# A change to a kernel

A Trainium2 kernel in Tile for eight cores. Each change is traced through the code before it is run; then its result is given, and at the end why.

## The inputs

From the reference program:

~~~python
kernel_name = 'mk_perceiver_d1_seqx_r4_670a15'
~~~

The reference program's inputs, by name, type and shape, before any split over the cores:

~~~text
x: bfloat16 [4, 256, 256]
ctx_1024: bfloat16 [4, 4096, 256]
L0_xattn_w1_w: bfloat16 [256, 256]
L0_xattn_w1_b: bfloat16 [256]
L0_xattn_w2_w: bfloat16 [256, 512]
L0_xattn_w2_b: bfloat16 [256]
L0_attn_q_w: bfloat16 [256, 256]
L0_attn_q_b: bfloat16 [256]
L0_attn_k_w: bfloat16 [256, 256]
L0_attn_k_b: bfloat16 [256]
L0_attn_v_w: bfloat16 [256, 256]
L0_attn_v_b: bfloat16 [256]
L0_attn_o_w: bfloat16 [256, 256]
L0_attn_o_b: bfloat16 [256]
L0_ffn_gate_w: bfloat16 [8, 256]
L0_ffn_wg: bfloat16 [8, 1024, 256]
L0_ffn_wu: bfloat16 [8, 1024, 256]
L0_ffn_wd: bfloat16 [8, 256, 1024]
~~~

## The kernel

This version passes the check below. Parts that the changes do not touch are left out, as marked.

~~~python
import ml_dtypes
import numpy as np
from concourse import bass, mybir
from concourse.replica_groups import get_hbm_peer
BF = mybir.dt.bfloat16
F32 = mybir.dt.float32
I32 = mybir.dt.int32
ACTF = mybir.ActivationFunctionType
OP = mybir.AluOpType
AX = mybir.AxisListType
GROUPS = [list(range(8))]
NEG = -1.0e30
CAP = 64
def input_shard_spec():
    pair = ("core_a", "core_b")
    return {
        "x": (pair, None, None),
        "ctx_1024": (pair, "hbm", None),
    }
def kernel(tc, ins, outs):
    nc = tc.nc
    PE = nc.tensor
    V = nc.vector
    A = nc.scalar
    G = nc.gpsimd
# ... lines 26 to 32 stand in the diff
    ok = (k[None, :] >= q[:, None]) & (k[None, :] <= q[:, None] + 64)
    first = ok & ((blk[:, None] == 1) | (k[None, :] >= 64))
    mask_np = np.where(np.stack([first, ok]), 0.0, NEG).astype(ml_dtypes.bfloat16)
    const_d = nc.inline_tensor(const_np, name="const_tab")
    mask_d = nc.inline_tensor(mask_np, name="mask_tab")
    with (
        tc.tile_pool(name="sb", bufs=1) as sb,
        tc.tile_pool(name="wk", bufs=2) as wk,
        tc.tile_pool(name="pS", bufs=2, space=bass.MemoryType.PSUM) as pS,
        tc.tile_pool(name="pT", bufs=4, space=bass.MemoryType.PSUM) as pT,
    ):
        def T(shape, dt, name):
            return sb.tile(shape, dt, name=name)
        def ps2(name="s"):
            return pS.tile([128, 1024], F32, name=name, tag="s")
        def ps(name="m"):
            return pT.tile([128, 512], F32, name=name, tag="t")
        def pt(name="t"):
            return pT.tile([128, 512], F32, name=name, tag="t")[:].bitcast(BF)
# ... lines 52 to 58 stand in the diff
        A.dma_start(out=cst[:, 0:128], in_=const_d[:, 0:128])
        xin = ins["x"][0]
        nc.sync.dma_start(out=x_bf[:, 0, :], in_=xin[bass.ds(half * 128, 128), :])
        nc.sync.dma_start(out=x_bf[:, 1, :], in_=xin[bass.ds(128 - half * 128, 128), :])
        A.dma_start(out=w1n[:], in_=ins["L0_xattn_w1_w"].rearrange("(n p) d -> p n d", p=128))
        csrc = ins["ctx_1024"][0].rearrange("(n p) d -> p n d", p=128)
        for i in range(4):
            (A if i == 0 else nc.sync).dma_start(out=ctx[:, 4 * i : 4 * i + 4, :], in_=csrc[:, 4 * i : 4 * i + 4, :])
        b1r = T([2, 128], BF, "b1r")
        G.dma_start(out=b1r[:], in_=ins["L0_xattn_w1_b"].rearrange("(n p) -> n p", p=128))
        w2n = T([128, 2, 512], BF, "w2n")
        G.dma_start(out=w2n[:], in_=ins["L0_xattn_w2_w"].rearrange("(n p) d -> p n d", p=128))
        wn = {}
# ... lines 72 to 78 stand in the diff
        wun = T([128, 8, 256], BF, "wun")
        wdn = T([128, 2, 1024], BF, "wdn")
        wsrc = {nm: ins[f"L0_ffn_{nm}"] for nm in ("wg", "wu", "wd")}
        def expert_view(nm, e):
# ... lines 83 to 100 stand in the diff
        tri = cst[:, 128:256]
        iota = cst[:, 256:384]
        ones = T([128, 128], BF, "ones")
        V.memset(ones[:], 1.0)
        one = ones[0:1, :]
        epsb = T([128, 1], F32, "epsb")
        V.memset(epsb[:], 1e-5)
        def tr(dst, src):
            PE.transpose(dst, src, ident[0 : src.shape[0], 0 : src.shape[0]])
        def rstd(src, nm):
            st = wk.tile([128, 6], F32, name="st" + nm)
            mv = wk.tile([128, 2], F32, name="mv" + nm)
            rs = wk.tile([128, 1], F32, name="rs" + nm)
            V.bn_stats(out=st[:], in_=src)
            V.bn_aggr(out=mv[:], in_=st[:])
            A.activation(rs[:], mv[:, 1:2], ACTF.Ln, bias=epsb[:, 0:1])
            A.activation(rs[:], rs[:], ACTF.Exp, scale=-0.5)
            return mv, rs
        def layernorm(src, dst, nm):
            mv, rs = rstd(src, nm)
            V.tensor_scalar(dst, src, mv[:, 0:1], rs[:, 0:1], OP.subtract, OP.mult)
        def wtrans(src, nm, ncol):
            p = pt(nm)
            for dc in range(ncol // 128):
                for oc in range(2):
                    tr(p[:, dc * 256 + oc * 128 : dc * 256 + oc * 128 + 128], src[:, oc, dc * 128 : dc * 128 + 128])
            return p
        h1 = T([128, 2, 256], BF, "h1")
        w1T = T([128, 2, 256], BF, "w1T")
# ... lines 130 to 137 left out
        cv = T([128, 2, 2], F32, "cv")
# ... lines 139 to 141 left out
        zA = T([128, 130], F32, "zA")
        zB = T([128, 128], F32, "zB")
        rA = T([128, 130], F32, "rA")
        rB = T([128, 128], F32, "rB")
        zs = {1: zA[:].bitcast(BF)[:, 0:256], 0: zB[:].bitcast(BF)}
        zr = {0: rA[:].bitcast(BF)[:, 0:256], 1: rB[:].bitcast(BF)}
        w2T = T([128, 4, 256], BF, "w2T")
        base = T([128, 2, 256], BF, "base")
        units = [(1, 0), (1, 1), (0, 0), (0, 1)]
        cps, sps, pr, ptp, prT, ozp, oTt, z0 = {}, {}, {}, {}, {}, {}, {}, {}
        def ctx_mm(i):
            cps[i] = pt("cp")
            for dc in range(2):
                for j in range(4):
                    tr(cps[i][:, dc * 512 + j * 128 : dc * 512 + j * 128 + 128], ctx[:, 4 * i + j, dc * 128 : dc * 128 + 128])
        def ctx_cp(i, dc, op):
            op(ctxT[:, dc, 512 * i : 512 * i + 512], cps[i][:, 512 * dc : 512 * dc + 512])
        def s_mm(u):
            t, kh = units[u]
            sps[u] = ps2()
            for c in range(2):
                for dc in range(2):
                    k0 = 1024 * kh + 512 * c
                    PE.matmul(sps[u][:, 512 * c : 512 * c + 512], lhsT=bfT[:, dc, t * 128 : t * 128 + 128], rhs=ctxT[:, dc, k0 : k0 + 512], start=dc == 0, stop=dc == 1)
        def s_max(u):
            t, kh = units[u]
            V.tensor_reduce(negm[:, t, kh : kh + 1], sps[u][:], AX.X, OP.max, negate=True)
        def s_exp(u, c):
            t, kh = units[u]
            if c == 0:
                pr[u] = wk.tile([128, 8, 128], BF, name="pr")
            A.activation(
                pr[u][:, 4 * c : 4 * c + 4, :].rearrange("p a b -> p (a b)"), sps[u][:, 512 * c : 512 * c + 512], ACTF.Exp,
                bias=negm[:, t, kh : kh + 1], accum_out=ssum[:, t, kh, c : c + 1],
            )
        def stats(t):
            V.tensor_tensor(negM[:, t : t + 1], negm[:, t, 0:1], negm[:, t, 1:2], OP.min)
            A.activation(av[:, t, :], negm[:, t, :], ACTF.Exp, bias=negM[:, t : t + 1], scale=-1.0)
            V.tensor_mul(ssum[:, t], av[:, t, :].unsqueeze(2).to_broadcast([128, 2, 2]), ssum[:, t])
            V.tensor_reduce(stot[:, t : t + 1], ssum[:, t].rearrange("p a b -> p (a b)"), AX.X, OP.add)
            V.reciprocal(rtot[:, t : t + 1], stot[:, t : t + 1])
            V.tensor_scalar_mul(cv[:, t, :], av[:, t, :], rtot[:, t : t + 1])
            A.activation(lse[:, 1 - t : 2 - t], stot[:, t : t + 1], ACTF.Ln)
            V.tensor_sub(zA[:, 129 - t : 130 - t], lse[:, 1 - t : 2 - t], negM[:, t : t + 1])
        def pt_mm(u, c):
            if c == 0:
                ptp[u] = pt("pp")
                prT[u] = wk.tile([128, 8, 128], BF, name="prT")
            for j in range(4 * c, 4 * c + 4):
                tr(ptp[u][:, j * 128 : j * 128 + 128], pr[u][:, j, :])
        def pt_cp(u, c, op):
            op(prT[u][:, 4 * c : 4 * c + 4, :].rearrange("p a b -> p (a b)"), ptp[u][:, 512 * c : 512 * c + 512])
        def o_mm(u):
            t, kh = units[u]
            ozp[u] = ps("oz")
            for dc in range(2):
                for j in range(8):
                    PE.matmul(ozp[u][:, dc * 128 : dc * 128 + 128], lhsT=ctx[:, 8 * kh + j, dc * 128 : dc * 128 + 128], rhs=prT[u][:, j, :], start=j == 0, stop=j == 7)
            oTt[u] = wk.tile([128, 2, 128], BF, name="oT")
        def o_cp(u):
            A.copy(oTt[u][:].rearrange("p a b -> p (a b)"), ozp[u][:, 0:256])
        def z_mm(u):
            for dc in range(2):
                PE.matmul(ozp[u][:, 256:512], lhsT=oTt[u][:, dc, :], rhs=w2T[:, 2 + dc, :], start=dc == 0, stop=dc == 1)
        def z_out(u):
            t, kh = units[u]
            if kh == 0:
                z0[t] = wk.tile([128, 256], F32, name="z0")
                A.mul(z0[t][:], ozp[u][:, 256:512], cv[:, t, 0:1])
            else:
                V.scalar_tensor_tensor(zs[t], ozp[u][:, 256:512], cv[:, t, 1:2], z0[t][:], OP.mult, OP.add)
        def send(dst, src, stream):
            with tc.collective(replica_groups=GROUPS, shared_outs=[dst[:]], sems=1, stream=stream) as cc:
                (recv,) = cc.sems
                for arm in tc.SwitchCoreId(engines=[mybir.EngineType.Pool], n=128):
                    peer = get_hbm_peer(arm.pa)
                    cc.remote_dma(
                        dst[:], src[:], remote_sem=recv, pid=peer.peer_pid,
                        routing_id=peer.peer_routing_id, dma_engine_mask=peer.peer_dma_mask,
                    )
                cc.wait_inc(recv, 16, acquire=[dst[:]])
        def make_base(t):
            p = ps("bs")
            PE.matmul(p[:, 0:256], lhsT=one, rhs=b2r[:], start=True, stop=False)
# ... lines 226 to 231 stand in the diff
            p = wtrans(w1n, "w1p", 256)
            AC(w1T[:].rearrange("p a b -> p (a b)"), p[:, 0:512])
            ctx_mm(0)
            ln = {t: rstd(x_bf[:, t, :], f"a{t}") for t in (1, 0)}
            ctx_cp(0, 0, AC)
            for t in (1, 0):
                V.tensor_scalar(h1[:, t, :], x_bf[:, t, :], ln[t][0][:, 0:1], ln[t][1][:, 0:1], OP.subtract, OP.mult)
            ctx_cp(0, 1, AC)
            ctx_mm(1)
            hp = pt()
            for t in (1, 0):
                for dc in range(2):
                    tr(hp[:, dc * 256 + t * 128 : dc * 256 + t * 128 + 128], h1[:, t, dc * 128 : dc * 128 + 128])
            bp = ps()
            for t in (1, 0):
                tt = slice(t * 128, t * 128 + 128)
                DV(h1T[:, :, tt], hp[:, 0:512].rearrange("p (a b) -> p a b", a=2)[:, :, tt])
                for kc in range(2):
                    for dc in range(2):
                        PE.matmul(bp[:, kc * 256 + t * 128 : kc * 256 + t * 128 + 128], lhsT=w1T[:, dc, kc * 128 : kc * 128 + 128], rhs=h1T[:, dc, tt], start=dc == 0, stop=dc == 1)
                if t == 1:
                    p = pt()
                    tr(p[:, 0:2], b1r[:])
                    DV(b1c[:], p[:, 0:2])
                for kc in range(2):
                    V.tensor_scalar(bfT[:, kc, tt], bp[:, kc * 256 + t * 128 : kc * 256 + t * 128 + 128], b1c[:, kc : kc + 1], 1.0 / 16.0, OP.add, OP.mult)
                if t == 1:
                    ctx_cp(1, 0, AC)
                    ctx_cp(1, 1, AC)
# ... lines 261 to 272 left out
            p = wtrans(w2n, "w2p", 512)
            AC(w2T[:].rearrange("p a b -> p (a b)"), p[:])
            pt_mm(0, 0)
            pt_mm(0, 1)
            pt_cp(0, 0, DV)
            pt_cp(0, 1, DV)
            s_exp(1, 0)
            s_mm(2)
            s_exp(1, 1)
            s_max(2)
            o_mm(0)
            o_cp(0)
            pt_mm(1, 0)
            pt_mm(1, 1)
            pt_cp(1, 0, DV)
            pt_cp(1, 1, DV)
            s_mm(3)
            stats(1)
            s_exp(2, 0)
            s_exp(2, 1)
            z_mm(0)
            z_out(0)
            s_max(3)
            o_mm(1)
            o_cp(1)
            pt_mm(2, 0)
            pt_mm(2, 1)
            pt_cp(2, 0, DV)
            pt_cp(2, 1, DV)
            z_mm(1)
            s_exp(3, 0)
            s_exp(3, 1)
            z_out(1)
            stats(0)
            o_mm(2)
            o_cp(2)
            pt_mm(3, 0)
            pt_mm(3, 1)
            pt_cp(3, 0, DV)
# ... lines 312 to 509 stand in the diff
                xe[:].rearrange("p r c s -> p r (c s)"), xs[:].rearrange("p e c s -> p e (c s)"),
# ... lines 511 to 537 stand in the diff
                pp = ps2("gu")
                pg, pu = pp[:, 0:512], pp[:, 512:1024]
            else:
                pg, pu = ps("g")[:], ps("u")[:]
            for w, dst in ((wgT, pg), (wuT, pu)):
                for hc in range(2):
                    PE.matmul(dst, lhsT=w[:, hc, ic * 128 : ic * 128 + 128], rhs=xe[:, :, hc, :].rearrange("p r (c s) -> p c r s", s=16), start=hc == 0, stop=hc == 1)
            sg = wk.tile([128, 512], BF, name="sg")
            A.activation(sg[:], pg, ACTF.Silu)
            V.tensor_mul(hid[:, ic, :], sg[:], pu)
        ys = T([128, 4, 256], BF, "ys")
        ye = T([128, 4, 256], BF, "ye")
        for c in range(4):
            p = ps()
            for ic in range(8):
                PE.matmul(p[:, 0:256], lhsT=hid[:, ic, 128 * c : 128 * c + 128], rhs=wdT[:, ic, :], start=ic == 0, stop=ic == 7)
            (V.tensor_copy if c % 2 == 0 else A.copy)(ys[:, c, :], p[:, 0:256])
        for k in range(2):
            part = ye[:, 2 * k : 2 * k + 2, :]
            with tc.collective(replica_groups=GROUPS, shared_outs=[part], sems=1, stream=f"ret{k}") as cc:
# ... lines 558 to 596 stand in the diff
        fin = T([128, 256], BF, "fin")
        V.tensor_add(fin[:], p[:, 0:256], x2[:])
        allr = T([128, 8, 256], BF, "allr")
        osrc = outs[0][:, :, :].flatten().rearrange("(r p f) -> p r f", r=8, p=128)
        for k in range(2):
            part = allr[64 * k : 64 * k + 64]
            with tc.collective(replica_groups=GROUPS, shared_outs=[part], sems=1, stream=f"gath{k}") as cc:
                (recv,) = cc.sems
                inc = cc.remote_dma_broadcast_einops(part, fin[64 * k : 64 * k + 64, :], remote_sem=recv, repeat="R p f -> S p R f")
                cc.wait_inc(recv, inc, acquire=[part])
            (nc.sync if k == 0 else A).dma_start(out=osrc[64 * k : 64 * k + 64], in_=part)
~~~

## The check

Each version is built for the chip and then run in the instruction-level simulator with its race detector on. The run must end, and the outputs must be finite and agree with the reference within bounds. A version can fail by a data race, a semaphore race, a deadlock, NaN or inf, wrong values, a read of memory that it has not written, or a refusal by the build. The simulator fills memory that was never written with NaN and refuses most reads of bytes that still belong to an earlier tile. Tile gives a tile its slot at its first write; tiles of one tag take their slots in the order in which the code first writes them, while other ready work may be reordered; a deadlock over slots is found when the kernel is built.

## Change 1, to the kernel above

~~~diff
--- before.py
+++ after.py
@@ -26,7 +26,9 @@
     ident_np = np.eye(128, dtype=np.float32)
     tri_np = np.triu(np.ones((128, 128), np.float32), 1)
     iota_np = np.tile(np.arange(1, 129, dtype=np.float32)[None, :], (128, 1))
-    const_np = np.concatenate([ident_np, tri_np, iota_np], axis=1).astype(ml_dtypes.bfloat16)
+    parity = (np.arange(128) // 16) % 2
+    par_np = np.stack([1 - parity, parity], axis=1).astype(np.float32)
+    const_np = np.concatenate([ident_np, tri_np, iota_np, par_np], axis=1).astype(ml_dtypes.bfloat16)
     q = np.arange(128) % 64
     blk = np.arange(128) // 64
     k = np.arange(128)
@@ -52,7 +54,7 @@
         A.preload_act_table_set("natural_log_exp_and_others")
         pid = nc.sync.partition_id()
         half = pid % 2
-        cst = T([128, 384], BF, "cst")
+        cst = T([128, 386], BF, "cst")
         x_bf = T([128, 2, 256], BF, "x_bf")
         w1n = T([128, 2, 256], BF, "w1n")
         ctx = T([128, 16, 256], BF, "ctx")
@@ -72,7 +74,7 @@
         for nm in ("q", "k", "v", "o"):
             wn[nm] = T([128, 2, 256], BF, "wn_" + nm)
             G.dma_start(out=wn[nm][:], in_=ins[f"L0_attn_{nm}_w"].rearrange("(n p) d -> p n d", p=128))
-        nc.sync.dma_start(out=cst[:, 128:384], in_=const_d[:, 128:384])
+        nc.sync.dma_start(out=cst[:, 128:386], in_=const_d[:, 128:386])
         mask = T([128, 128], BF, "mask")
         nc.sync.dma_start(out=mask[:], in_=mask_d[bass.ds(half, 1), :, :].rearrange("a p k -> (a p) k"))
         wgn = T([128, 8, 256], BF, "wgn")
@@ -83,18 +85,13 @@
             return wsrc[nm][bass.ds(e, 1), :, :].rearrange("a (n p) d -> p (a n) d", p=128)
         for nm, dst in (("wg", wgn), ("wu", wun), ("wd", wdn)):
             nc.sync.dma_start(out=dst[:], in_=expert_view(nm, pid))
-        brow = T([10, 128], BF, "brow")
-        G.memset(brow[:], 0.0)
+        brow = T([6, 128], BF, "brow")
         b2r = T([1, 256], BF, "b2r")
         obr = T([1, 256], BF, "obr")
         gaten = T([8, 256], BF, "gaten")
         G.dma_start(out=b2r[:], in_=ins["L0_xattn_w2_b"].rearrange("(a n) -> a n", a=1))
-        G.dma_start(out=brow[0:2, :], in_=ins["L0_attn_v_b"].rearrange("(n p) -> n p", p=128))
-        for r, nm in ((2, "q"), (6, "k")):
-            G.dma_start(
-                out=brow[r : r + 4, :].rearrange("g (j d) -> g j d", d=32)[:, :, 0:16],
-                in_=ins[f"L0_attn_{nm}_b"].rearrange("(g j d) -> g j d", g=4, d=16),
-            )
+        for r, nm in ((0, "v"), (2, "q"), (4, "k")):
+            G.dma_start(out=brow[r : r + 2, :], in_=ins[f"L0_attn_{nm}_b"].rearrange("(n p) -> n p", p=128))
         G.dma_start(out=obr[:], in_=ins["L0_attn_o_b"].rearrange("(a n) -> a n", a=1))
         G.dma_start(out=gaten[:], in_=ins["L0_ffn_gate_w"][:, :])
         ident = cst[:, 0:128]
@@ -226,6 +223,71 @@
             for dc in range(2):
                 PE.matmul(p[:, 0:256], lhsT=h1T[:, dc, t * 128 : t * 128 + 128], rhs=w2T[:, dc, :], start=False, stop=dc == 1)
             V.tensor_add(base[:, t, :], p[:, 0:256], x_bf[:, t, :])
+        wgT = T([128, 2, 1024], BF, "wgT")
+        wuT = T([128, 2, 1024], BF, "wuT")
+        wdT = T([128, 8, 256], BF, "wdT")
+        wT = {nm: T([128, 2, 256], BF, "wT_" + nm) for nm in ("q", "k", "v", "o")}
+        gT = T([128, 2, 8], BF, "gT")
+        pm = T([128, 2], F32, "pm")
+        bcol = T([128, 6], F32, "bcol")
+        bvb = T([128, 2], BF, "bvb")
+        bq = T([128, 2], F32, "bq")
+        bqm = T([128, 2], F32, "bqm")
+        obr2 = T([1, 256], BF, "obr2")
+        cb = T([128, 2], F32, "cb")
+        wp = T([128, 2], F32, "wp")
+        wo = T([128, 2], F32, "wo")
+        wc = T([128, 1], F32, "wc")
+        pre = T([128, 2, 256], F32, "pre")
+        x1 = T([128, 2, 256], BF, "x1")
+        h2 = T([128, 2, 256], BF, "h2")
+        h2T = T([128, 2, 192], BF, "h2T")
+        QT = T([128, 2, 2, 128], BF, "QT")
+        KT = T([128, 2, 192], BF, "KT")
+        Va = T([128, 2, 16, 32], BF, "Va")
+        G.memset(Va[:], 1.0)
+        nm4 = T([128, 4, 4], BF, "nm4")
+        Pw = T([128, 4, 4, 128], BF, "Pw")
+        PwT = T([128, 16, 128], BF, "PwT")
+        rec = T([128, 16, 1], F32, "rec")
+        att = T([128, 16, 16], BF, "att")
+        attT = T([128, 2, 128], BF, "attT")
+        x2 = T([128, 256], BF, "x2")
+        x2T = T([128, 2, 128], BF, "x2T")
+        h3 = T([128, 256], BF, "h3")
+        top = T([128, 8], F32, "top")
+        sel = T([128, 8], BF, "sel")
+        pos = T([128, 8], F32, "pos")
+        S0 = T([128, 8, CAP], BF, "S0")
+        nv1 = T([128, 1], F32, "nv1")
+        ew = T([128, 8], F32, "ew")
+        den = T([128, 1], F32, "den")
+        wgt = T([128, 8], F32, "wgt")
+        wov = T([128, 8], F32, "wov")
+        cntf = T([1, 1], F32, "cntf")
+        cnti = T([1, 1], I32, "cnti")
+        W0 = T([128, 4, 8, 16], BF, "W0")
+        W0T = T([128, 4, 128], BF, "W0T")
+        xs = T([128, 8, 2, CAP], BF, "xs")
+        xe = T([128, 8, 2, CAP], BF, "xe")
+        gsum = T([8, 1], F32, "gsum")
+        gcen = T([8, 256], BF, "gcen")
+        def weight(nm, op, *args):
+            p = wtrans(wn[nm], "wp", 256)
+            op(wT[nm][:].rearrange("p a b -> p (a b)"), p[:, 0:512], *args)
+        def expert_piece(k, ops=None):
+            expert_part(k, (wgn, wun, wdn), (wgT, wuT, wdT), ops or (A.copy, A.copy))
+        def expert_part(k, raw, dst, ops):
+            p = pt("ep")
+            src, out, m = raw[k // 2], dst[k // 2], k % 2
+            for i in range(8):
+                if k < 4:
+                    tr(p[:, i * 128 : i * 128 + 128], src[:, i, m * 128 : m * 128 + 128])
+                else:
+                    tr(p[:, i * 128 : i * 128 + 128], src[:, i % 2, (4 * m + i // 2) * 128 : (4 * m + i // 2) * 128 + 128])
+            for h in range(2):
+                view = out[:, m, 512 * h : 512 * h + 512] if k < 4 else out[:, 4 * m + 2 * h : 4 * m + 2 * h + 2, :].rearrange("p a b -> p (a b)")
+                ops[h](view, p[:, 512 * h : 512 * h + 512])
         DV, AC = V.tensor_copy, A.copy
         eng = mybir.EngineType
         with tc.manual_schedule(engines={eng.PE, eng.Activation, eng.DVE}):
@@ -312,198 +374,190 @@
             pt_cp(3, 1, DV)
             z_mm(2)
             z_out(2)
+            V.tensor_reduce(gsum[:], gaten[:], AX.X, OP.add)
+            V.tensor_scalar_mul(gsum[:], gsum[:], -1.0 / 256.0)
+            V.tensor_scalar_add(gcen[:], gaten[:], gsum[:, 0:1])
             make_base(0)
             o_mm(3)
+            weight("q", A.mul, 0.25)
             o_cp(3)
             make_base(1)
+            weight("k", A.copy)
+            for t in range(2):
+                V.tensor_sub(cb[:, t : t + 1], zA[:, 129 - t : 130 - t], rA[:, 128 + t : 129 + t])
+            V.tensor_scalar_min(cb[:], cb[:], 80.0)
+            A.activation(cb[:], cb[:], ACTF.Exp)
+            V.tensor_scalar_add(wp[:], cb[:], 1.0)
+            V.reciprocal(wp[:], wp[:])
+            V.tensor_mul(wo[:], wp[:], cb[:])
+            V.tensor_mul(wc[:], wo[:, 0:1], cv[:, 0, 1:2])
+            V.scalar_tensor_tensor(pre[:, 0, :], zr[0], wp[:, 0:1], base[:, 0, :], OP.mult, OP.add)
+            V.scalar_tensor_tensor(pre[:, 0, :], z0[0][:], wo[:, 0:1], pre[:, 0, :], OP.mult, OP.add)
             z_mm(3)
             z_out(3)
+            V.scalar_tensor_tensor(x1[:, 0, :], ozp[3][:, 256:512], wc[:, 0:1], pre[:, 0, :], OP.mult, OP.add)
+            V.scalar_tensor_tensor(pre[:, 1, :], zs[1], wo[:, 1:2], base[:, 1, :], OP.mult, OP.add)
+            weight("v", A.copy)
+            weight("o", A.copy)
+            gp = pt()
+            for dc in range(2):
+                tr(gp[:, dc * 8 : dc * 8 + 8], gcen[:, dc * 128 : dc * 128 + 128])
+            A.copy(gT[:].rearrange("p a b -> p (a b)"), gp[:, 0:16])
+            sw = [ps2("sw") for _ in range(2)]
+            sb_ = [sw[j // 2][:, 512 * (j % 2) : 512 * (j % 2) + 512] for j in range(4)]
+            for j in range(4):
+                PE.matmul(sb_[j], lhsT=ident, rhs=mask[:].unsqueeze(1).to_broadcast([128, 4, 128]), start=True, stop=True)
+            bp = pt()
+            tr(bp[:, 0:6], brow[:])
+            expert_piece(0)
+            ln = {0: rstd(x1[:, 0, :], "b0")}
+            expert_piece(1)
+            V.tensor_copy(pm[:], cst[:, 384:386])
+            V.tensor_copy(bcol[:], bp[:, 0:6])
+            V.tensor_copy(bvb[:], bp[:, 0:2])
+            V.tensor_scalar(h2[:, 0, :], x1[:, 0, :], ln[0][0][:, 0:1], ln[0][1][:, 0:1], OP.subtract, OP.mult)
+            hp = pt()
+            for dc in range(2):
+                tr(hp[:, dc * 256 : dc * 256 + 128], h2[:, 0, dc * 128 : dc * 128 + 128])
+            hv = hp[:, 0:512].rearrange("p (a b) -> p a b", a=2)
+            V.tensor_copy(h2T[:, :, 64:192], hv[:, :, 0:128])
+            V.scalar_tensor_tensor(x1[:, 1, :], zr[1], wp[:, 1:2], pre[:, 1, :], OP.mult, OP.add)
+            ln[1] = rstd(x1[:, 1, :], "b1")
+            V.tensor_scalar_mul(bq[:], bcol[:, 2:4], 0.25)
+            V.tensor_scalar_mul(bqm[:], bq[:], pm[:, 1:2])
+            qp = ps("qp")
+            for c in range(2):
+                for dc in range(2):
+                    PE.matmul(qp[:, c * 128 : c * 128 + 128], lhsT=wT["q"][:, dc, c * 128 : c * 128 + 128], rhs=h2T[:, dc, 64:192], start=dc == 0, stop=dc == 1)
+            V.tensor_scalar(h2[:, 1, :], x1[:, 1, :], ln[1][0][:, 0:1], ln[1][1][:, 0:1], OP.subtract, OP.mult)
+            kp = ps("kp")
+            kv = kp[:, 0:384].rearrange("p (a b) -> p a b", a=2)
+            for c in range(2):
+                for dc in range(2):
+                    PE.matmul(kv[:, c, 64:192], lhsT=wT["k"][:, dc, c * 128 : c * 128 + 128], rhs=h2T[:, dc, 64:192], start=dc == 0, stop=dc == 1)
+            for dc in range(2):
+                tr(hp[:, dc * 256 + 128 : dc * 256 + 256], h2[:, 1, dc * 128 : dc * 128 + 128])
+            V.tensor_copy(h2T[:, :, 0:64], hv[:, :, 192:256])
+            for c in range(2):
+                A.activation(QT[:, c, 1, :], qp[:, c * 128 : c * 128 + 128], ACTF.Identity, bias=bqm[:, c : c + 1], scale=pm[:, 1:2])
+                V.tensor_scalar(QT[:, c, 0, :], qp[:, c * 128 : c * 128 + 128], bq[:, c : c + 1], pm[:, 0:1], OP.add, OP.mult)
+            for c in range(2):
+                for dc in range(2):
+                    PE.matmul(kv[:, c, 0:64], lhsT=wT["k"][:, dc, c * 128 : c * 128 + 128], rhs=h2T[:, dc, 0:64], start=dc == 0, stop=dc == 1)
+            V.tensor_scalar_add(KT[:, 0, :], kv[:, 0, :], bcol[:, 4:5])
+            A.activation(KT[:, 1, :], kv[:, 1, :], ACTF.Identity, bias=bcol[:, 5:6])
+            for j in range(4):
+                for c in range(2):
+                    for e in range(2):
+                        for sq in range(2):
+                            PE.matmul(
+                                sb_[j][sq * 64 : sq * 64 + 64, (2 * c + e) * 128 : (2 * c + e) * 128 + 128],
+                                lhsT=QT[32 * j : 32 * j + 32, c, e, sq * 64 : sq * 64 + 64],
+                                rhs=KT[32 * j : 32 * j + 32, c, sq * 64 : sq * 64 + 128],
+                                start=False, stop=True, skip_group_check=True,
+                            )
+            vp = ps("vp")
+            for sq in (1, 0):
+                for dc in range(2):
+                    PE.matmul(vp[:, sq * 256 : sq * 256 + 256], lhsT=h2T[:, dc, sq * 64 : sq * 64 + 128], rhs=wT["v"][:, dc, :], start=dc == 0, stop=dc == 1)
+            for sq in range(2):
+                A.copy(Va[:, sq, :, 0:16], vp[:, sq * 256 : sq * 256 + 256].rearrange("p (h d) -> p h d", d=16))
+            wpt = {}
+            def w_sub(j):
+                PE.matmul(sb_[j], lhsT=ident, rhs=nm4[:, j, :].unsqueeze(2).to_broadcast([128, 4, 128]), start=False, stop=True, skip_group_check=True)
+                A.activation(Pw[:, j].rearrange("p a b -> p (a b)"), sb_[j], ACTF.Exp)
+            def w_tr(j, op):
+                if j % 2 == 0:
+                    wpt[j // 2] = pt("wpt")
+                q0 = 512 * (j % 2)
+                for g in range(4):
+                    tr(wpt[j // 2][:, q0 + g * 128 : q0 + g * 128 + 128], Pw[:, j, g, :])
+                op(PwT[:, 4 * j : 4 * j + 4, :].rearrange("p a b -> p (a b)"), wpt[j // 2][:, q0 : q0 + 512])
+            def w_pv(j):
+                for g in range(4):
+                    hd = 8 * (g // 2) + 2 * j + g % 2
+                    for sq in range(2):
+                        PE.matmul(po[sq * 64 : sq * 64 + 64, hd, 0:17], lhsT=PwT[:, 4 * j + g, sq * 64 : sq * 64 + 64], rhs=Va[:, sq, hd, 0:17], start=True, stop=True)
+            for j in range(4):
+                V.tensor_reduce(nm4[:, j, :], sb_[j].rearrange("p (g n) -> p g n", g=4), AX.X, OP.max, negate=True)
+            obp = ps("obp")
+            for dc in range(2):
+                PE.matmul(obp[0:1, 0:256], lhsT=bvb[:, dc : dc + 1], rhs=wT["o"][:, dc, :], start=dc == 0, stop=dc == 1)
+            w_sub(0)
+            w_sub(1)
+            w_tr(0, A.copy)
+            w_sub(2)
+            w_tr(1, V.tensor_copy)
+            w_sub(3)
+            po = ps("pw")[:].rearrange("p (h d) -> p h d", d=32)
+            w_pv(0)
+            w_tr(2, V.tensor_copy)
+            w_pv(1)
+            V.tensor_add(obr2[:], obp[0:1, 0:256], obr[:])
+            w_tr(3, V.tensor_copy)
+            w_pv(2)
+            w_pv(3)
+            expert_piece(2)
+            V.reciprocal(rec[:], po[:, :, 16:17])
+            V.tensor_mul(att[:], po[:, :, 0:16], rec[:].to_broadcast([128, 16, 16]))
+            px = ps("px")
+            PE.matmul(px[:, 0:256], lhsT=ident, rhs=x1[:, 0, :], start=True, stop=False)
+            PE.matmul(px[:, 0:256], lhsT=one, rhs=obr2[:], start=False, stop=False)
+            ap_ = pt()
+            for dc in range(2):
+                tr(ap_[:, dc * 128 : dc * 128 + 128], att[:].rearrange("p h d -> p (h d)")[:, dc * 128 : dc * 128 + 128])
+            V.tensor_copy(attT[:].rearrange("p a b -> p (a b)"), ap_[:, 0:256])
+            for dc in range(2):
+                PE.matmul(px[:, 0:256], lhsT=attT[:, dc, :], rhs=wT["o"][:, dc, :], start=False, stop=dc == 1)
+            A.copy(x2[:], px[:, 0:256])
+            ln3 = rstd(px[:, 0:256], "c")
+            xp = pt()
+            for dc in range(2):
+                tr(xp[:, dc * 128 : dc * 128 + 128], x2[:, dc * 128 : dc * 128 + 128])
+            V.tensor_copy(x2T[:].rearrange("p a b -> p (a b)"), xp[:, 0:256])
+            expert_piece(3)
+            pl = ps("pl")
+            for dc in range(2):
+                PE.matmul(pl[:, 0:8], lhsT=x2T[:, dc, :], rhs=gT[:, dc, :], start=dc == 0, stop=dc == 1)
+            V.tensor_scalar(h3[:], x2[:], ln3[0][:, 0:1], ln3[1][:, 0:1], OP.subtract, OP.mult)
+            V.max(out=top[:], in_=pl[:, 0:8])
+            V.tensor_scalar(sel[:], pl[:, 0:8], top[:, 1:2], None, OP.is_ge)
+            PE.matmul(pl[:, 8:16], lhsT=tri, rhs=sel[:], start=True, stop=True)
+            PE.matmul(pl[0:1, 16:24], lhsT=ones[:, 0:1], rhs=sel[:], start=True, stop=True)
+            V.tensor_scalar(nv1[:], top[:, 0:1], ln3[1][:, 0:1], -1.0, OP.mult, OP.mult)
+            A.activation(ew[:], pl[:, 0:8], ACTF.Exp, bias=nv1[:, 0:1], scale=ln3[1][:, 0:1])
+            expert_piece(4)
+            V.scalar_tensor_tensor(pos[:], pl[:, 8:16], 1.0, sel[:], OP.add, OP.mult)
+            dp = [ps("dp") for _ in range(2)]
+            for hh in range(2):
+                V.tensor_tensor(
+                    S0[:, 4 * hh : 4 * hh + 4, :], iota[:, 0:CAP].unsqueeze(1).to_broadcast([128, 4, CAP]),
+                    pos[:, 4 * hh : 4 * hh + 4].unsqueeze(2).to_broadcast([128, 4, CAP]), OP.is_equal,
+                )
+                for hc in range(2):
+                    PE.matmul(dp[hc][:, 256 * hh : 256 * hh + 256], lhsT=h3[:, hc * 128 : hc * 128 + 128], rhs=S0[:, 4 * hh : 4 * hh + 4, :].rearrange("p e s -> p (e s)"), start=True, stop=True)
+            V.tensor_copy(xs[:, :, 0, :], dp[0][:].rearrange("p (e s) -> p e s", e=8))
+            A.copy(xs[:, :, 1, :], dp[1][:].rearrange("p (e s) -> p e s", e=8))
+            V.tensor_reduce(cntf[:], pl[0:1, 16:24], AX.X, OP.max)
+            V.tensor_copy(cnti[:], cntf[:])
+            V.tensor_mul(wgt[:], ew[:], sel[:])
+            V.tensor_reduce(den[:], wgt[:], AX.X, OP.add)
+            V.reciprocal(den[:], den[:])
+            V.tensor_scalar_mul(wgt[:], wgt[:], den[:, 0:1])
+            V.tensor_scalar(wov[:], pos[:], float(CAP), None, OP.is_gt)
+            V.tensor_mul(wov[:], wov[:], wgt[:])
+            V.tensor_mul(
+                W0[:].rearrange("p c e s -> p e c s"), S0[:].rearrange("p e (c s) -> p e c s", s=16),
+                wgt[:].unsqueeze(2).unsqueeze(3).to_broadcast([128, 8, 4, 16]),
+            )
+            A.preload_act_table_set("silu_and_others")
+            expert_piece(5)
+            wtp = pt()
+            for c in range(4):
+                tr(wtp[:, c * 128 : c * 128 + 128], W0[:, c].rearrange("p e s -> p (e s)"))
+            A.copy(W0T[:].rearrange("p a b -> p (a b)"), wtp[:, 0:512])
         send(rA, zA, "pairA")
         send(rB, zB, "pairB")
-        bcol = T([128, 10], F32, "bcol")
-        p = pt()
-        tr(p[:, 0:10], brow[:])
-        V.tensor_copy(bcol[:], p[:, 0:10])
-        V.tensor_scalar_mul(bcol[:, 2:6], bcol[:, 2:6], 0.25)
-        wT = {}
-        for nm in ("q", "k"):
-            wT[nm] = T([128, 2, 16, 32], BF, "wT_" + nm)
-            G.memset(wT[nm][:], 0.0)
-            p = wtrans(wn[nm], "wp", 256)
-            src = p[:, 0:512].rearrange("p (a h d) -> p a h d", a=2, d=16)
-            for dc in range(2):
-                if nm == "q":
-                    A.mul(wT[nm][:, dc, :, 0:16], src[:, dc], 0.25)
-                else:
-                    A.copy(wT[nm][:, dc, :, 0:16], src[:, dc])
-        for nm in ("v", "o"):
-            wT[nm] = T([128, 2, 256], BF, "wT_" + nm)
-            p = wtrans(wn[nm], "wp", 256)
-            A.copy(wT[nm][:].rearrange("p a b -> p (a b)"), p[:, 0:512])
-        gT = T([128, 2, 8], BF, "gT")
-        p = pt()
-        for dc in range(2):
-            tr(p[:, dc * 8 : dc * 8 + 8], gaten[:, dc * 128 : dc * 128 + 128])
-        V.tensor_copy(gT[:].rearrange("p a b -> p (a b)"), p[:, 0:16])
-        sw = [ps2("sw") for _ in range(2)]
-        sb_ = [sw[j // 2][:, 512 * (j % 2) : 512 * (j % 2) + 512] for j in range(4)]
-        for j in range(4):
-            PE.matmul(sb_[j], lhsT=ident, rhs=mask[:].unsqueeze(1).to_broadcast([128, 4, 128]), start=True, stop=True)
-        cb = T([128, 2], F32, "cb")
-        for t in range(2):
-            V.tensor_sub(cb[:, t : t + 1], zA[:, 129 - t : 130 - t], rA[:, 128 + t : 129 + t])
-        V.tensor_scalar_min(cb[:], cb[:], 80.0)
-        A.activation(cb[:], cb[:], ACTF.Exp)
-        V.tensor_scalar_add(cb[:], cb[:], 1.0)
-        V.reciprocal(cb[:], cb[:])
-        x1 = T([128, 2, 256], BF, "x1")
-        h2 = T([128, 2, 256], BF, "h2")
-        h2T = T([128, 2, 192], BF, "h2T")
-        dz = T([128, 2, 256], BF, "dz")
-        p = pt()
-        for t in range(2):
-            V.tensor_add(base[:, t, :], base[:, t, :], zs[t])
-        for t in range(2):
-            V.tensor_sub(dz[:, t, :], zr[t], zs[t])
-            V.scalar_tensor_tensor(x1[:, t, :], dz[:, t, :], cb[:, t : t + 1], base[:, t, :], OP.mult, OP.add)
-            layernorm(x1[:, t, :], h2[:, t, :], "b")
-            for dc in range(2):
-                tr(p[:, dc * 256 + t * 128 : dc * 256 + t * 128 + 128], h2[:, t, dc * 128 : dc * 128 + 128])
-            if t == 0:
-                V.tensor_copy(h2T[:, :, 64:192], p[:, 0:512].rearrange("p (a b) -> p a b", a=2)[:, :, 0:128])
-            else:
-                V.tensor_copy(h2T[:, :, 0:64], p[:, 0:512].rearrange("p (a b) -> p a b", a=2)[:, :, 192:256])
-        QT = T([128, 4, 128], BF, "QT")
-        KT = T([128, 4, 192], BF, "KT")
-        p = ps()
-        for g in range(4):
-            for dc in range(2):
-                PE.matmul(p[:, g * 128 : g * 128 + 128], lhsT=wT["q"][:, dc, 4 * g : 4 * g + 4, :], rhs=h2T[:, dc, 64:192], start=dc == 0, stop=dc == 1)
-        V.tensor_add(QT[:], p[:].rearrange("p (g n) -> p g n", g=4), bcol[:, 2:6].unsqueeze(2).to_broadcast([128, 4, 128]))
-        for gg in range(2):
-            p = ps()
-            for g in range(2):
-                for dc in range(2):
-                    PE.matmul(p[:, g * 192 : g * 192 + 192], lhsT=wT["k"][:, dc, 8 * gg + 4 * g : 8 * gg + 4 * g + 4, :], rhs=h2T[:, dc, :], start=dc == 0, stop=dc == 1)
-            V.tensor_add(
-                KT[:, 2 * gg : 2 * gg + 2, :], p[:, 0:384].rearrange("p (g n) -> p g n", g=2),
-                bcol[:, 6 + 2 * gg : 8 + 2 * gg].unsqueeze(2).to_broadcast([128, 2, 192]),
-            )
-        Va = T([128, 2, 16, 32], BF, "Va")
-        G.memset(Va[:], 1.0)
-        p = ps()
-        for s in range(2):
-            for dc in range(2):
-                PE.matmul(p[:, s * 256 : s * 256 + 256], lhsT=h2T[:, dc, s * 64 : s * 64 + 128], rhs=wT["v"][:, dc, :], start=dc == 0, stop=dc == 1)
-        for s in range(2):
-            A.copy(Va[:, s, :, 0:16], p[:, s * 256 : s * 256 + 256].rearrange("p (h d) -> p h d", d=16))
-        nm4 = T([128, 4, 4], BF, "nm4")
-        Pw = T([128, 4, 4, 128], BF, "Pw")
-        for j in range(4):
-            for g in range(4):
-                for s in range(2):
-                    PE.matmul(
-                        sb_[j][s * 64 : s * 64 + 64, g * 128 : g * 128 + 128],
-                        lhsT=QT[32 * j : 32 * j + 32, g, s * 64 : s * 64 + 64],
-                        rhs=KT[32 * j : 32 * j + 32, g, s * 64 : s * 64 + 128],
-                        start=False, stop=True, skip_group_check=True,
-                    )
-        for j in range(4):
-            V.tensor_reduce(nm4[:, j, :], sb_[j].rearrange("p (g n) -> p g n", g=4), AX.X, OP.max, negate=True)
-            PE.matmul(sb_[j], lhsT=ident, rhs=nm4[:, j, :].unsqueeze(2).to_broadcast([128, 4, 128]), start=False, stop=True, skip_group_check=True)
-            A.activation(Pw[:, j].rearrange("p a b -> p (a b)"), sb_[j], ACTF.Exp)
-        PwT = T([128, 16, 128], BF, "PwT")
-        for c in range(2):
-            p = pt()
-            for i in range(8):
-                tr(p[:, i * 128 : i * 128 + 128], Pw[:, 2 * c + i // 4, i % 4, :])
-            (V.tensor_copy if c == 0 else A.copy)(PwT[:, 8 * c : 8 * c + 8, :].rearrange("p a b -> p (a b)"), p[:])
-        po = ps("pw")[:].rearrange("p (h d) -> p h d", d=32)
-        for j in range(4):
-            for g in range(4):
-                hd = 4 * g + j
-                for s in range(2):
-                    PE.matmul(
-                        po[s * 64 : s * 64 + 64, hd, 0:17],
-                        lhsT=PwT[:, 4 * j + g, s * 64 : s * 64 + 64],
-                        rhs=Va[:, s, hd, 0:17], start=True, stop=True,
-                    )
-        rec = T([128, 16, 1], F32, "rec")
-        V.reciprocal(rec[:], po[:, :, 16:17])
-        att = T([128, 16, 16], BF, "att")
-        V.tensor_mul(att[:], po[:, :, 0:16], rec[:].to_broadcast([128, 16, 16]))
-        attT = T([128, 2, 128], BF, "attT")
-        p = pt()
-        for dc in range(2):
-            tr(p[:, dc * 128 : dc * 128 + 128], att[:].rearrange("p h d -> p (h d)")[:, dc * 128 : dc * 128 + 128])
-        for dc in range(2):
-            V.tensor_scalar_add(attT[:, dc, :], p[:, dc * 128 : dc * 128 + 128], bcol[:, dc : dc + 1])
-        p = ps()
-        PE.matmul(p[:, 0:256], lhsT=one, rhs=obr[:], start=True, stop=False)
-        for dc in range(2):
-            PE.matmul(p[:, 0:256], lhsT=attT[:, dc, :], rhs=wT["o"][:, dc, :], start=False, stop=dc == 1)
-        x2 = T([128, 256], BF, "x2")
-        V.tensor_add(x2[:], p[:, 0:256], x1[:, 0, :])
-        h3 = T([128, 256], BF, "h3")
-        layernorm(x2[:], h3[:], "c")
-        h3T = T([128, 2, 128], BF, "h3T")
-        p = pt()
-        for dc in range(2):
-            tr(p[:, dc * 128 : dc * 128 + 128], h3[:, dc * 128 : dc * 128 + 128])
-        V.tensor_copy(h3T[:].rearrange("p a b -> p (a b)"), p[:, 0:256])
-        pl = ps()
-        for dc in range(2):
-            PE.matmul(pl[:, 0:8], lhsT=h3T[:, dc, :], rhs=gT[:, dc, :], start=dc == 0, stop=dc == 1)
-        lg = T([128, 8], F32, "lg")
-        V.tensor_copy(lg[:], pl[:, 0:8])
-        top = T([128, 8], F32, "top")
-        V.max(out=top[:], in_=lg[:])
-        sel = T([128, 8], BF, "sel")
-        V.tensor_scalar(sel[:], lg[:], top[:, 1:2], None, OP.is_ge)
-        pp = ps()
-        PE.matmul(pp[:, 0:8], lhsT=tri, rhs=sel[:], start=True, stop=True)
-        pos = T([128, 8], F32, "pos")
-        V.scalar_tensor_tensor(pos[:], pp[:, 0:8], 1.0, sel[:], OP.add, OP.mult)
-        S0 = T([128, 8, CAP], BF, "S0")
-        V.tensor_tensor(
-            S0[:], iota[:, 0:CAP].unsqueeze(1).to_broadcast([128, 8, CAP]),
-            pos[:].unsqueeze(2).to_broadcast([128, 8, CAP]), OP.is_equal,
-        )
-        nv1 = T([128, 1], F32, "nv1")
-        V.tensor_scalar_mul(nv1[:], top[:, 0:1], -1.0)
-        ew = T([128, 8], F32, "ew")
-        ew_i = A.activation(ew[:], lg[:], ACTF.Exp, bias=nv1[:, 0:1])
-        den = T([128, 1], F32, "den")
-        wgt = T([128, 8], F32, "wgt")
-        V.tensor_mul(wgt[:], ew[:], sel[:])
-        V.tensor_reduce(den[:], wgt[:], AX.X, OP.add)
-        V.reciprocal(den[:], den[:])
-        V.tensor_scalar_mul(wgt[:], wgt[:], den[:, 0:1])
-        wgT = T([128, 2, 1024], BF, "wgT")
-        wuT = T([128, 2, 1024], BF, "wuT")
-        wdT = T([128, 8, 256], BF, "wdT")
-        def expert_transpose(g, u, d, gt, ut, dt_):
-            for src, dst in ((g, gt), (u, ut)):
-                for hc in range(2):
-                    p = pt("ep")
-                    for ic in range(8):
-                        tr(p[:, ic * 128 : ic * 128 + 128], src[:, ic, hc * 128 : hc * 128 + 128])
-                    V.tensor_copy(dst[:, hc, 0:512], p[:, 0:512])
-                    A.copy(dst[:, hc, 512:1024], p[:, 512:1024])
-            for c in range(2):
-                p = pt("ep")
-                for i in range(4):
-                    for hc in range(2):
-                        tr(p[:, i * 256 + hc * 128 : i * 256 + hc * 128 + 128], d[:, hc, (4 * c + i) * 128 : (4 * c + i) * 128 + 128])
-                V.tensor_copy(dt_[:, 4 * c : 4 * c + 2, :].rearrange("p a b -> p (a b)"), p[:, 0:512])
-                A.copy(dt_[:, 4 * c + 2 : 4 * c + 4, :].rearrange("p a b -> p (a b)"), p[:, 512:1024])
-        expert_transpose(wgn, wun, wdn, wgT, wuT, wdT)
-        xs = T([128, 8, 2, CAP], BF, "xs")
-        xe = T([128, 8, 2, CAP], BF, "xe")
-        for hc in range(2):
-            p = ps()
-            PE.matmul(p[:], lhsT=h3[:, hc * 128 : hc * 128 + 128], rhs=S0[:].rearrange("p e s -> p (e s)"), start=True, stop=True)
-            (V.tensor_copy if hc == 0 else A.copy)(xs[:, :, hc, :], p[:].rearrange("p (e s) -> p e s", e=8))
         with tc.collective(replica_groups=GROUPS, shared_outs=[xe[:]], sems=1, stream="disp") as cc:
             (recv,) = cc.sems
             inc = cc.remote_dma_broadcast_einops(
@@ -511,27 +565,39 @@
                 remote_sem=recv, rearrange="R p S f -> S p R f",
             )
             cc.wait_inc(recv, inc, acquire=[xe[:]])
-        with tc.issue_after(ew_i.ins):
-            A.preload_act_table_set("silu_and_others")
-        W0 = T([128, 4, 8, 16], BF, "W0")
-        V.tensor_mul(
-            W0[:].rearrange("p c e s -> p e c s"), S0[:].rearrange("p e (c s) -> p e c s", s=16),
-            wgt[:].unsqueeze(2).unsqueeze(3).to_broadcast([128, 8, 4, 16]),
-        )
-        W0T = T([128, 4, 128], BF, "W0T")
-        p = pt()
-        for c in range(4):
-            tr(p[:, c * 128 : c * 128 + 128], W0[:, c].rearrange("p e s -> p (e s)"))
-        A.copy(W0T[:].rearrange("p a b -> p (a b)"), p[:, 0:512])
-        wov = T([128, 8], F32, "wov")
-        V.tensor_scalar(wov[:], pos[:], float(CAP), None, OP.is_gt)
-        V.tensor_mul(wov[:], wov[:], wgt[:])
-        cntf = T([1, 1], F32, "cntf")
-        cnti = T([1, 1], I32, "cnti")
-        p = ps()
-        PE.matmul(p[0:1, 0:8], lhsT=ones[:, 0:1], rhs=sel[:], start=True, stop=True)
-        V.tensor_reduce(cntf[:], p[0:1, 0:8], AX.X, OP.max)
-        V.tensor_copy(cnti[:], cntf[:])
+        cnt = nc.values_load(cnti[0:1, 0:1], engines=[eng.PE, eng.Activation, eng.DVE, eng.SP, eng.Pool], min_val=0, max_val=128)
+        with tc.If(cnt > CAP):
+            h3T2 = T([128, 2, 128], BF, "h3T2")
+            acc = T([128, 256], F32, "acc")
+            V.tensor_copy(acc[:], x2[:])
+            p = pt()
+            for dc in range(2):
+                tr(p[:, dc * 128 : dc * 128 + 128], h3[:, dc * 128 : dc * 128 + 128])
+            V.tensor_copy(h3T2[:].rearrange("p a b -> p (a b)"), p[:, 0:256])
+            for e in range(8):
+                raw = {}
+                for nm, shape in (("wg", [128, 8, 256]), ("wu", [128, 8, 256]), ("wd", [128, 2, 1024])):
+                    raw[nm] = wk.tile(shape, BF, name="raw_" + nm)
+                    nc.sync.dma_start(out=raw[nm][:], in_=wsrc[nm][e].rearrange("(n p) d -> p n d", p=128))
+                gt = wk.tile([128, 2, 1024], BF, name="ov_g")
+                ut = wk.tile([128, 2, 1024], BF, name="ov_u")
+                dt_ = wk.tile([128, 8, 256], BF, name="ov_d")
+                for k in range(6):
+                    expert_part(k, (raw["wg"], raw["wu"], raw["wd"]), (gt, ut, dt_), (V.tensor_copy, A.copy))
+                hd_ = wk.tile([128, 8, 128], BF, name="ov_h")
+                for ic in range(8):
+                    pg, pu = ps("g"), ps("u")
+                    for w, dst in ((gt, pg), (ut, pu)):
+                        for hc in range(2):
+                            PE.matmul(dst[:, 0:128], lhsT=w[:, hc, ic * 128 : ic * 128 + 128], rhs=h3T2[:, hc, :], start=hc == 0, stop=hc == 1)
+                    sg = wk.tile([128, 128], BF, name="ov_s")
+                    A.activation(sg[:], pg[:, 0:128], ACTF.Silu)
+                    V.tensor_mul(hd_[:, ic, :], sg[:], pu[:, 0:128])
+                p = ps()
+                for ic in range(8):
+                    PE.matmul(p[:, 0:256], lhsT=hd_[:, ic, :], rhs=dt_[:, ic, :], start=ic == 0, stop=ic == 7)
+                V.scalar_tensor_tensor(acc[:], p[:, 0:256], wov[:, e : e + 1], acc[:], OP.mult, OP.add)
+            V.tensor_copy(x2[:], acc[:])
         hid = T([128, 8, 512], BF, "hid")
         for ic in range(8):
             if ic % 2 == 0:
@@ -558,39 +624,6 @@
                 (recv,) = cc.sems
                 inc = cc.remote_dma_broadcast_einops(part, ys[:, 2 * k : 2 * k + 2, :], remote_sem=recv, rearrange="R (S p) c f -> S (R p) c f")
                 cc.wait_inc(recv, inc, acquire=[part])
-        eng = mybir.EngineType
-        cnt = nc.values_load(cnti[0:1, 0:1], engines=[eng.PE, eng.Activation, eng.DVE, eng.SP, eng.Pool], min_val=0, max_val=128)
-        with tc.If(cnt > CAP):
-            h3T2 = T([128, 2, 128], BF, "h3T2")
-            acc = T([128, 256], F32, "acc")
-            V.tensor_copy(acc[:], x2[:])
-            p = pt()
-            for dc in range(2):
-                tr(p[:, dc * 128 : dc * 128 + 128], h3[:, dc * 128 : dc * 128 + 128])
-            V.tensor_copy(h3T2[:].rearrange("p a b -> p (a b)"), p[:, 0:256])
-            for e in range(8):
-                raw = {}
-                for nm, shape in (("wg", [128, 8, 256]), ("wu", [128, 8, 256]), ("wd", [128, 2, 1024])):
-                    raw[nm] = wk.tile(shape, BF, name="raw_" + nm)
-                    nc.sync.dma_start(out=raw[nm][:], in_=wsrc[nm][e].rearrange("(n p) d -> p n d", p=128))
-                gt = wk.tile([128, 2, 1024], BF, name="ov_g")
-                ut = wk.tile([128, 2, 1024], BF, name="ov_u")
-                dt_ = wk.tile([128, 8, 256], BF, name="ov_d")
-                expert_transpose(raw["wg"], raw["wu"], raw["wd"], gt, ut, dt_)
-                hd_ = wk.tile([128, 8, 128], BF, name="ov_h")
-                for ic in range(8):
-                    pg, pu = ps("g"), ps("u")
-                    for w, dst in ((gt, pg), (ut, pu)):
-                        for hc in range(2):
-                            PE.matmul(dst[:, 0:128], lhsT=w[:, hc, ic * 128 : ic * 128 + 128], rhs=h3T2[:, hc, :], start=hc == 0, stop=hc == 1)
-                    sg = wk.tile([128, 128], BF, name="ov_s")
-                    A.activation(sg[:], pg[:, 0:128], ACTF.Silu)
-                    V.tensor_mul(hd_[:, ic, :], sg[:], pu[:, 0:128])
-                p = ps()
-                for ic in range(8):
-                    PE.matmul(p[:, 0:256], lhsT=hd_[:, ic, :], rhs=dt_[:, ic, :], start=ic == 0, stop=ic == 7)
-                V.scalar_tensor_tensor(acc[:], p[:, 0:256], wov[:, e : e + 1], acc[:], OP.mult, OP.add)
-            V.tensor_copy(x2[:], acc[:])
         p = ps()
         for c in range(4):
             PE.matmul(p[:, 0:256], lhsT=W0T[:, c, :], rhs=ye[:, c, :], start=c == 0, stop=c == 3)
~~~

### Trace

1. The diff, in order.
 - Constants: `par_np` adds two columns to `const_np`; `cst` grows from 384 to 386 columns, and its second DMA moves 128:386.
 - `brow` becomes [6,128] without memset, filled by three DMAs: v in rows 0:2, q in 2:4, k in 4:6.
 - Tile declarations move ahead of the manual block. `weight`, `expert_piece` and `expert_part` are new, using PSUM tag "t".
 - The manual block for PE, Activation and DVE grows: gate centring, weight transposes, the pair merge (`cb`, `wp`, `wo`, `pre`, `x1`), attention, routing and `W0T`.
 - `send(rA, zA, "pairA")` and `send(rB, zB, "pairB")` stay as context lines, now below all of that. The old code between them and the dispatch collective is removed.
 - The overflow `tc.If` moves from after the return collectives to before `hid`.

2. Constants and biases. Columns 384:386 hold 1-parity and parity of `p // 16`. `cst[:, 128:386]` takes 258 columns from `const_d[:, 128:386]`, which has 128*3+2 = 386. `brow` rows 0..5 are all written, and `tr(bp[:, 0:6], brow[:])` uses a 6x6 corner of `ident`. Does the lost memset leave a hole? No: each bias has 256 values, filling two rows of 128.

3. Head layout. Dense q and k put 16 heads of 16 dims into two chunks of 128. Row group `32*j` of chunk c holds heads 8c+2j and 8c+2j+1. For j=0, c=0, e=1, `QT[:, c, 1, :]` keeps only partitions 16..31, which is head 1. `hd = 8 * (g // 2) + 2 * j + g % 2` gives 1 for g=1; j=3, g=3 gives 8+6+1 = 15. For e=1 the activation computes pm*qp + bq*pm, the same as (qp+bq)*pm. These indices agree.

4. The v bias moves into `obr2 = bvb . wT["o"] + obr`. The normalised attention weights sum to one, so a constant added to each value row passes through to the output projection. Both operands of `obp` are BF tiles, and DVE reads the result from PSUM. This closes.

5. PSUM slots, tag "t" with 4 buffers. At `vp` the live tiles are `hp`, `qp`, `kp` and `vp`, and the earlier readers come before the next tile in DVE and Activation order. Around `w_tr(2)` the live ones are `obp`, `wpt[0]`, `po` and `wpt[1]`; `wpt[0]` was drained by `w_tr(1)`. At `dp`: `pl`, the piece-4 tile and two `dp` make four. `expert_piece(5)` follows the copies that free `dp`, and the piece-4 tile is drained earlier. Tag "s": the two `sw` tiles follow the last reads of `sps[2]` and `sps[3]`. No slot cycle shows.

6. Accumulation. `sb_[j]` is first filled over the full 512 columns with `start=True`, then added to with `start=False`. On the PSUM page, a matmul without `first_mm` adds where the bit is set; the mask matmul set all 512 columns on all four quadrants. In `kp`, the later `kv[:, c, 0:64]` groups start after the 64:192 groups ended, and a start clears bits, not data. `pl` columns 8:16 and 16:24 are likewise separate finished groups. These hold.

7. Routing. `gcen` subtracts the row mean of the gate weights, so `x2 @ gcen^T` equals the centred product, and the row's rstd is positive, so top-2 order is kept. `ew` uses scale rstd and bias -top*rstd, matching the softmax shift. `cntf` reads `pl[0:1, 16:24]` after its matmul. This closes.

8. The pair merge: who writes `rA` and `rB`? The first reader is
 `V.tensor_sub(cb[:, t : t + 1], zA[:, 129 - t : 130 - t], rA[:, 128 + t : 129 + t])`.
 For t=0 it reads `rA[:, 128:129]`; for t=1, `rA[:, 129:130]`. Next, `pre[:, 0, :]` reads `zr[0]`, a bitcast view of `rA[:, 0:128]`, and `x1[:, 1, :]` reads `zr[1]`, a view of `rB`. The only printed writers are the remote DMAs inside `send`: `cc.remote_dma(dst[:], src[:], remote_sem=recv, ...)` followed by `cc.wait_inc(recv, 16, acquire=[dst[:]])`.

9. Is either send called before these readers? Before the change, the block ended at `z_out(3)`, then both sends ran, then `cb` was formed: write before read. After it, `cb`, `pre`, `x1` and everything to `W0T` stand inside `with tc.manual_schedule(...)`, while both sends stand below. The printed lines between `zA`'s `stats(0)` write and the `cb` lines hold no send. Lines 261 to 272 are left out, but they precede `z_mm(0)`, `z_out(1)` and `stats(0)`, so they come too early to carry a completed `zA`.

10. Could Tile move the send ahead of the reads? Dependencies follow the traced accesses. The `cb` read is traced first, so the send's write to `rA` is a write after a read and must wait for it. The receive wait therefore comes after the reads and cannot guard them. Moreover `rA` gets its slot at its first write, which is the send; at the `tensor_sub` there is neither data nor an earlier writer to wait for. Nothing closes this suspicion: on every schedule obeying traced order, the peer's bytes are absent. `rB` has the same fault at `x1[:, 1, :]`.

11. Remaining places. Dispatch reads `xs`, written in the block, and acquires `xe`. `values_load` of `cnti` follows its DVE copy. The moved overflow branch uses `x2`, `h3` and `wov`, all written earlier, and updates `x2` before `fin`. The sends still match across cores, so no semaphore count is lost.

12. Ranking. The certain fault is the read of `rA` by the `cb` subtraction, ahead of the only call that writes it. The `rB` read follows later. Were execution to continue, the never-written bytes would be NaN, but the unwritten read itself is met first. A builder complaint about an unplaced tile or a slot cycle is a lesser possibility. The forecast is a read of memory never written.

Verdict before the run: it reads memory that it has not written, or goes out of bounds (chance of passing: 4 in 100).

### Result

The version read memory that it had not written, or went out of bounds.

~~~text
concourse.bass_interp.WorkerFailure: Worker process crashed during simulation: 1 (exit code 1), 2 (exit code 1), 3 (exit code 1), 4 (exit code 1), 5 (exit code 1), 6 (exit code 1), 7 (exit code 1), 8 (exit code 1)
Worker 1 raised RuntimeError: Attempt to read data for sbuf tensor rA_172 (id: 42) accessed memory that's uninitialized
(The other workers' errors are in this exception's `raised`, and on stderr.)
~~~

## Trying a fix

Steps 8 to 10 found this fault: the uninitialized sbuf tensor `rA_172` is `rA`, first read by the `cb` subtraction. Each `send` must precede its first reader and follow its source's last writer: `stats(0)` completes `zA`, and `z_out(3)` writes `zB`. Both calls therefore move into the block.

~~~diff
--- before.py
+++ after.py
@@ -367,4 +367,5 @@
             z_out(1)
             stats(0)
+            send(rA, zA, "pairA")
             o_mm(2)
             o_cp(2)
@@ -396,4 +397,5 @@
             z_mm(3)
             z_out(3)
+            send(rB, zB, "pairB")
             V.scalar_tensor_tensor(x1[:, 0, :], ozp[3][:, 256:512], wc[:, 0:1], pre[:, 0, :], OP.mult, OP.add)
             V.scalar_tensor_tensor(pre[:, 1, :], zs[1], wo[:, 1:2], base[:, 1, :], OP.mult, OP.add)
@@ -557,6 +559,4 @@
                 tr(wtp[:, c * 128 : c * 128 + 128], W0[:, c].rearrange("p e s -> p (e s)"))
             A.copy(W0T[:].rearrange("p a b -> p (a b)"), wtp[:, 0:512])
-        send(rA, zA, "pairA")
-        send(rB, zB, "pairB")
         with tc.collective(replica_groups=GROUPS, shared_outs=[xe[:]], sems=1, stream="disp") as cc:
             (recv,) = cc.sems
~~~

The `cb` subtraction and `zr[0]` then wait for the count of `pairA`, and `zr[1]` for that of `pairB`. Neither send needs a result formed from its own receive buffer, and `pairA` needs nothing of `pairB`, so no cycle between peers appears. The `SwitchCoreId` arms run on Pool, which the manual block does not list. The remaining risks are a refusal of a collective inside that block and a fault in the later attention or routing code that the crash hid. Chance of passing: 84 in 100.

The patched version passed the check.

The run confirms that the build accepts both collectives inside the manual block and that every later check holds; the patched version was not run on a chip. The patch cures the fault, adds no more order than the merge needs and gives up no part of the change. Both sends moved in one run, so neither hunk was tested alone. The printed code shows no other place to mend.

## Why change 1 failed

`cc.wait_inc` by default holds no engine: of this core's accesses to the buffers in `acquire=[dst[:]]`, only the later ones wait for the count, so a read traced before `send` is not held. Before the change both sends stood above the `cb` lines, and that order protected the reads of `rA` and `rB`.

A chip would be harmed too: the code's order lets the merge use whatever SBUF held instead of the peer's data.

The trace in hindsight. The forecast was right. Steps 8 to 10 decided it, and they hold: an acquire does not reach back to earlier reads.

The count in step 5, "At `dp`: `pl`, the piece-4 tile and two `dp` make four", holds: `pl` and the piece-4 tile are first written before the `dp` pair.

Step 9 rested on left-out lines for part of its argument, and closed it by position: they precede `stats(0)`.

The first result shows that the build had accepted the kernel, so the doubt in step 12 about an unplaced tile or a slot cycle is closed. The patched version has no pair send below its readers, and its pass bears out that the rest of the change agrees with the reference.

To carry over. When readers of a remotely written buffer move to an earlier place in a Tile kernel, check that the collective with its `acquire=` still stands above them and below the last write of its source.
